# A change to a kernel

A Trainium2 kernel in raw Bass. Each change is traced through the code before it is run; then its result is given, and at the end why.

## The inputs

From the reference program:

~~~python
kernel_name = 'mk_conv_seq_d1_conv_nhwc256_a1ae2d'
~~~

The reference program's inputs, by name, type and shape:

~~~text
x: float32 [8, 80, 80, 256]
L0_conv_decay_h: float32 [8, 80, 80]
L0_conv_decay_w: float32 [8, 80, 80]
L0_conv_qkv_w: float32 [256, 768]
L0_conv_qkv_b: float32 [768]
L0_conv_proj_w: float32 [256, 256]
L0_conv_proj_b: float32 [256]
L0_conv_ln1_g: float32 [256]
L0_conv_ln1_b: float32 [256]
L0_conv_ln2_g: float32 [256]
L0_conv_ln2_b: float32 [256]
L0_conv_ffn_w1: float32 [256, 512]
L0_conv_ffn_b1: float32 [512]
L0_conv_ffn_w2: float32 [512, 256]
L0_conv_ffn_b2: float32 [256]
L0_conv_gamma: float32 [256]
~~~

## The kernel

This version passes the check below. Parts that the changes do not touch are left out, as marked.

~~~python
from contextlib import ExitStack
import concourse.bass as bass
from concourse import mybir
ALU = mybir.AluOpType
ACT = mybir.ActivationFunctionType
F32 = mybir.dt.float32
F32R = mybir.dt.float32r
I32 = mybir.dt.int32
ds = bass.ds
P = 128
HEADS = 8
EPS = 1e-5
RSQRT_SEED = float(0x5F3759DF)
NEWTON_STEPS = 3
def shifted(unit, k):
    half, par = unit
    return half + (par + k) // 2, (par + k) % 2
def index(unit):
    return 2 * unit[0] + unit[1]
def one_slot(slot, s, count):
    slot((s // 2, s % 2), lambda k: 0 <= s + k < count)
def run_slots(eng, slot, count, back, ahead, start=None, stop=None):
    start = -ahead if start is None else start
    stop = count + back if stop is None else stop
    first = max(back + back % 2, start + start % 2)
    last = (count - ahead) // 2 * 2
    for s in range(start, first):
        one_slot(slot, s, count)
    with eng.Fori(first // 2, last // 2) as half:
        for par in range(2):
            slot((half, par), lambda k: True)
    for s in range(last, stop):
        one_slot(slot, s, count)
def run_images(eng, image, images):
    with eng.Fori(0, images - 1) as b:
        image(b, True)
    image(images - 1, False)
def build(nc, x, decay_h, decay_w, qkv_w, qkv_b, proj_w, proj_b, ln1_g, ln1_b, ln2_g, ln2_b,
          ffn_w1, ffn_b1, ffn_w2, ffn_b2, gamma, v_rows, out):
    B, H, W, C = x.shape
    assert H == W and C == 2 * P and H % 8 == 0
    N = H * W
    KC = C // P
    HD = C // HEADS
    HG = HEADS // KC
    FF = ffn_w1.shape[1]
    KF = FF // P
    T = 2
    STRIP = T * P
    STRIPS = N // STRIP
    LINES = 4
    CH = LINES * W
    CHUNKS = H // LINES
    ROWS, COLS = 1, 0
    COMBOS = [(g, d) for g in range(KC) for d in (ROWS, COLS)]
    CHUNKS_IMG = len(COMBOS) * CHUNKS
    assert N % STRIP == 0 and CHUNKS % 2 == 0 and HD == 32
    with ExitStack() as ctx:
        def sb(name, shape, dt=F32):
            return ctx.enter_context(nc.sbuf_tensor(name, shape, dt))
        def sem(name):
            return ctx.enter_context(nc.semaphore(name))
        img = sb("img", [P, 3 * KC - 1, N])
        ret, q_img, k_img = img[:, 0:KC], img[:, KC - 1:2 * KC - 1], img[:, 2 * KC - 1:3 * KC - 1]
        def strip_buffers(region, n):
            w = 2 * T * C
            return [region[:, i * w:(i + 1) * w].rearrange("p (u t c) -> p u t c", u=2, t=T) for i in range(n)]
        x_first, norm_first, v_stage = strip_buffers(img[:, 0], 3)
        x_second, norm_second, x_mid, y_stage = strip_buffers(k_img[:, 0], 4)
        act_f = k_img[:, 0, 8 * T * C:8 * T * C + KF * STRIP].rearrange("p (k n) -> p k n", k=KF)
        w_qkv = sb("w_qkv", [P, 2, KC, 3 * C], F32R)
        w_proj = sb("w_proj", [P, 2, KC, C], F32R)
        w_up = sb("w_up", [P, 2, KC, FF], F32R)
        w_down = sb("w_down", [P, 2, KF, C], F32R)
        h_t = sb("h_t", [P, 2, 2, KC, STRIP], F32R)
        ret_t = sb("ret_t", [P, 2, KC, STRIP], F32R)
        act_t = sb("act_t", [P, 2, KF, STRIP], F32R)
        decay = sb("decay", [H, 2, KC, HG * H])
        ident = sb("ident", [P, P])
        v_bias = sb("v_bias", [P, C])
        proj_bias = sb("proj_bias", [P, C])
        down_bias = sb("down_bias", [P, C])
        qk_bias = sb("qk_bias", [P, 2 * KC])
        up_bias = sb("up_bias", [P, KF])
        q_blocks = sb("q_blocks", [P, 2, HG, CH])
        k_chunk = sb("k_chunk", [P, 2, CH])
        v_chunk = sb("v_chunk", [H, 2, LINES, P])
        probs = sb("probs", [H, LINES, HG * H])
        bn = sb("bn", [P, 2, T, 6])
        mean_var = sb("mean_var", [P, 2, T, 2])
        var_eps = sb("var_eps", [P, 2, T])
        neg_half = sb("neg_half", [P, 2, T])
        rstd = sb("rstd", [P, 2, T])
        newton = sb("newton", [P, 2, T])
        shift = sb("shift", [P, 2, T])
        bank = [ctx.enter_context(nc.psum_tensor(f"bank{i}", [P, 512], F32)) for i in range(8)]
        t_bank = bank[0:2]
        q_bank, k_bank, v_bank = (bank[2], bank[4]), (bank[3], bank[5]), bank[6:8]
        proj_bank, up_bank, down_bank = bank[6:8], bank[2:4], bank[4:6]
        s_bank, o_bank = bank[0:4], bank[4:6]
        w_in, dw_in = sem("w_in"), sem("dw_in")
        ident_clear, ident_done = sem("ident_clear"), sem("ident_done")
        setup_v, setup_pe, setup_ready = sem("setup_v"), sem("setup_pe"), sem("setup_ready")
        setup_link = sem("setup_link")
        xa_in = [sem(f"xa_in{u}") for u in range(2)]
        xc_in = [sem(f"xc_in{u}") for u in range(2)]
        bn_done, mv_done, ve_done = sem("bn_done"), sem("mv_done"), sem("ve_done")
        bn_seen = sem("bn_seen")
        newton_step, shift_done = sem("newton_step"), sem("shift_done")
        norm1_done, norm2_done, t_done, hi_done, lo_done = sem("norm1_done"), sem("norm2_done"), sem("t_done"), sem("hi_done"), sem("lo_done")
        q_done, k_done, v_done = sem("q_done"), sem("k_done"), sem("v_done")
        qk_stored, v_copied, v_staged = sem("qk_stored"), sem("v_copied"), sem("v_staged")
        v_out = [sem(f"v_out{u}") for u in range(2)]
        v_in = [sem(f"v_in{u}") for u in range(2)]
        chunk_ready, scores_done, probs_done = sem("chunk_ready"), sem("scores_done"), sem("probs_done")
        pv_done, o_taken = sem("pv_done"), sem("o_taken")
        xb_done, ret_hi, ret_lo, proj_done = sem("xb_done"), sem("ret_hi"), sem("ret_lo"), sem("proj_done")
        mid_done, base_done = sem("mid_done"), sem("base_done")
        up_done, gelu_done, act_hi = sem("up_done"), sem("gelu_done"), sem("act_hi")
        act_lo = [sem(f"act_lo{u}") for u in range(2)]
        down_done, final_done = sem("down_done"), sem("final_done")
        y_out = [sem(f"y_out{u}") for u in range(2)]
        def strip_no(b, s):
            return b * STRIPS + index(s)
        def ln_no(b, phase, s):
            return b * 2 * STRIPS + phase * STRIPS + index(s)
        def chunk_no(b, m, c):
            return b * CHUNKS_IMG + m * CHUNKS + index(c)
        def landed(b, s):
            return (b * ((STRIPS + 1 - s[1]) // 2) + s[0] + 1) * 16
        def all_landed(b, par):
            return (b + 1) * ((STRIPS + 1 - par) // 2) * 16
# ... lines 133 to 135 left out
        def dram_strip(view, b, s):
            return view[ds(strip_no(b, s), 1)].rearrange("s p t c -> p (s t) c")
        def tokens(img, s):
            return img[:, :, ds(index(s) * STRIP, STRIP)]
        def lines(img, g, d, c):
            if d:
                return img[:, g, ds(index(c) * CH, CH)].rearrange("p (l n) -> p l n", l=LINES)
            return img[:, g].rearrange("p (h w) -> p w h", w=W)[:, ds(index(c) * LINES, LINES)]
        raw_q = q_img.rearrange("p k n -> p (k n)")
        at = [0]
        def staging(rows, n):
            at[0] += n
            return raw_q[:rows, at[0] - n:at[0]]
# ... lines 149 to 156 left out
        g1, b1, g2, b2 = (staging(P, KC) for _ in range(4))
        raw_qk_bias, raw_up_bias = staging(P, 2 * KC), staging(P, KF)
        def low_act(eng, b, s, half):
            ks = slice(half * KF // 2, (half + 1) * KF // 2)
            eng.wait_ge(act_hi, 2 * strip_no(b, s) + half + 1)
            eng.tensor_tensor(act_t[:, 1, ks], act_f[:, ks], act_t[:, 0, ks].bitcast(F32),
                              ALU.subtract).then_inc(act_lo[half], 1)
        block = ctx.enter_context(nc.Block())
        @block.sync
        def _(sp):
            def by_chunk(v, k):
                return v.rearrange("(k p) -> p k", k=k)
            for dst, src in ((raw_qkv, qkv_w.rearrange("(k p) n -> p k n", p=P)),
                             (raw_proj, proj_w.rearrange("(k p) n -> p k n", p=P)),
# ... lines 171 to 179 left out
                             (gamma_row, gamma.partition_broadcast(P))):
                sp.dma_start(dst, src, allow_slow_non_contiguous=True).then_inc(w_in, 16)
            for d, src in enumerate((decay_h, decay_w)):
                sp.dma_start(raw_decay[:, d], src.rearrange("e q k -> q e k")).then_inc(dw_in, 16)
            def load_first(b, s, inside):
                if inside(2):
                    sp.wait_ge(norm1_done, strip_no(b, shifted(s, 2)) + 1)
                u = shifted(s, 4)
                sp.dma_start(x_first[:, u[1]], dram_strip(x_tok, b, u)).then_inc(xa_in[u[1]], 16)
            def image(b, more):
                def load_v(m, c):
                    g, d = COMBOS[m]
                    v_img = v_rows[ds(b, 1), :, :, g * P:(g + 1) * P].rearrange("b h w c -> (b h) w c")
                    span = ds(index(c) * LINES, LINES)
                    src = v_img[span].rearrange("l p c -> p l c") if d == ROWS else v_img[:, span]
                    sp.dma_start(v_chunk[:, c[1]], src).then_inc(v_in[c[1]], 16)
                def stage_v(s, inside):
                    if inside(4):
                        load_first(b, s, inside)
                    if inside(0) and not inside(1):
                        sp.wait_ge(v_out[0], landed(b, (1, 0)))
                        sp.wait_ge(v_out[1], landed(b, (0, 1)))
                        for c in range(2):
                            load_v(0, (0, c))
                    if inside(0):
                        sp.wait_ge(v_staged, strip_no(b, s) + 1)
                        sp.dma_start(dram_strip(v_tok, b, s), v_stage[:, s[1]]).then_inc(v_out[s[1]], 16)
                run_slots(sp, stage_v, STRIPS, 0, 4, start=0)
                for u in range(2):
                    sp.wait_ge(v_out[u], all_landed(b, u))
                for m in range(len(COMBOS)):
                    def slot(c, inside, m=m):
                        if inside(0) and (m or inside(-2)):
                            sp.wait_ge(pv_done, (chunk_no(b, m, c) - 1) * LINES)
                            load_v(m, c)
                    run_slots(sp, slot, CHUNKS, 4, 0)
                    if m == KC:
                        sp.wait_ge(chunk_ready, b * CHUNKS_IMG + 2 * CHUNKS)
                        for u in range(2):
                            sp.dma_start(x_second[:, u], dram_strip(x_tok, b, (0, u))).then_inc(xc_in[u], 16)
                def second_pass(s, inside):
                    if inside(2) and inside(0):
                        sp.wait_ge(mid_done, strip_no(b, s) + 1)
                        u = shifted(s, 2)
                        sp.dma_start(x_second[:, u[1]], dram_strip(x_tok, b, u)).then_inc(xc_in[u[1]], 16)
                    if inside(-2):
                        u = shifted(s, -2)
                        sp.wait_ge(final_done, strip_no(b, u) + 1)
                        sp.dma_start(dram_strip(y_tok, b, u), y_stage[:, u[1]]).then_inc(y_out[u[1]], 16)
                def next_image(slots):
                    for i in slots:
                        one_slot(lambda s, inside: load_first(b + 1, s, inside), i, STRIPS)
                run_slots(sp, second_pass, STRIPS, 2, 2, stop=STRIPS - 1)
                if more:
                    sp.wait_ge(ret_lo, (b + 1) * STRIPS)
                    next_image((-4, -3))
                one_slot(second_pass, STRIPS - 1, STRIPS)
                one_slot(second_pass, STRIPS, STRIPS)
                if more:
                    next_image((-2, -1))
                one_slot(second_pass, STRIPS + 1, STRIPS)
# ... lines 241 to 243 left out
            for u in range(2):
                sp.wait_ge(y_out[u], all_landed(B - 1, u))
        @block.gpsimd
        def _(pool):
            pool.memset(ident[:, :], 0.0).then_inc(ident_clear, 1)
            pool.wait_ge(ident_clear, 1)
            pool.affine_select(out=ident[:, :], in_=ident[:, :], compare_op=ALU.not_equal, fill=1.0,
                               base=0, pattern=[[-1, P]], channel_multiplier=1).then_inc(ident_done, 1)
            def add_row(dst, src, row):
                return pool.tensor_tensor(dst, src, row[:, :].unsqueeze(1).broadcast_to([P, T, C]), ALU.add)
            pool.wait_ge(setup_ready, 1)
            def image(b, more):
                def first_pass(s, inside):
                    pool.wait_ge(v_copied, strip_no(b, s) + 1)
                    add_row(v_stage[:, s[1]], v_stage[:, s[1]], v_bias).then_inc(v_staged, 1)
                run_slots(pool, first_pass, STRIPS, 0, 0)
                def second_pass(s, inside):
                    if inside(1):
                        u = shifted(s, 1)
                        pool.wait_ge(xc_in[u[1]], landed(b, u))
                        add_row(x_second[:, u[1]], x_second[:, u[1]], proj_bias).then_inc(xb_done, 1)
                        pool.wait_ge(ret_hi, strip_no(b, u) + 1)
                        pool.tensor_tensor(ret_t[:, 1], tokens(ret, u), ret_t[:, 0].bitcast(F32),
                                           ALU.subtract).then_inc(ret_lo, 1)
                    if inside(-1):
                        low_act(pool, b, shifted(s, -1), 0)
                    if inside(0):
                        pool.wait_ge(mid_done, strip_no(b, s) + 1)
                        if inside(-2):
                            pool.wait_ge(y_out[s[1]], landed(b, s) - 16)
                        add_row(y_stage[:, s[1]], x_mid[:, s[1]], down_bias).then_inc(base_done, 1)
                run_slots(pool, second_pass, STRIPS, 2, 1)
            run_images(pool, image, B)
        @block.tensor
        def _(pe):
# ... lines 279 to 297 left out
            def transposes(par, x_norm):
                for k in range(KC):
                    for t in range(T):
                        last = pe.transpose(t_bank[par][:, k * STRIP + t * P:k * STRIP + (t + 1) * P],
                                            x_norm[:, par, t, k * P:(k + 1) * P], ident[:, :])
                last.then_inc(t_done, 1)
            def split_product(o, left, right, chunks):
                terms = [(k, a, c) for k in range(chunks) for a, c in ((0, 0), (0, 1), (1, 0))]
                for i, (k, a, c) in enumerate(terms):
                    last = pe.matmul(o, left(a, k), right(c, k), start=(i == 0), stop=(i == len(terms) - 1))
                return last
            def first_pass(b, s, inside):
                if inside(1):
                    u = shifted(s, 1)
                    pe.wait_ge(norm1_done, strip_no(b, u) + 1)
                    transposes(u[1], norm_first)
                if inside(0):
                    pe.wait_ge(lo_done, ln_no(b, 0, s) + 1)
                    if inside(-2):
                        pe.wait_ge(qk_stored, strip_no(b, s) - 1)
                        pe.wait_ge(v_copied, strip_no(b, s) - 1)
                    h = h_t[:, s[1]]
                    for dst, col, signal in ((q_bank, 0, q_done), (k_bank, C, k_done)):
                        for g in range(KC):
                            n = col + g * P
                            last = split_product(dst[s[1]][:, g * STRIP:(g + 1) * STRIP],
                                                 lambda a, k: w_qkv[:, a, k, n:n + P],
                                                 lambda c, k: h[:, c, k, :], KC)
                        last.then_inc(signal, 1)
                    for t in range(T):
                        last = split_product(v_bank[s[1]][:, t * C:(t + 1) * C],
                                             lambda a, k: h[:, a, k, t * P:(t + 1) * P],
                                             lambda c, k: w_qkv[:, c, k, 2 * C:3 * C], KC)
                    last.then_inc(v_done, 1)
            def image(b, more):
                run_slots(pe, lambda s, inside: first_pass(b, s, inside), STRIPS, 2, 1, start=1)
                pe.wait_ge(qk_stored, (b + 1) * STRIPS)
                PAIR = 2 * LINES
                def scores(half, j):
                    c, l = (half + j // PAIR, j % PAIR // LINES), j % LINES
                    if l == 0:
                        pe.wait_ge(chunk_ready, b * CHUNKS_IMG + index(c) + 1)
                    pe.matmul(s_bank[l][:H, 0:HG * H], k_chunk[:, c[1], l * H:(l + 1) * H],
                              q_blocks[:, c[1], :, l * H:(l + 1) * H],
                              start=True, stop=True).then_inc(scores_done, 1)
                def values(half, j, first):
                    c, l = (half, j // LINES), j % LINES
                    n = b * CHUNKS_IMG + index(c)
                    if l == 0:
                        pe.wait_ge(v_in[c[1]], (b * (CHUNKS_IMG // 2) + half + 1) * 16)
                        if not first:
                            pe.wait_ge(o_taken, n - 1)
                    pe.wait_ge(probs_done, n * LINES + l + 1)
                    for e in range(HG):
                        last = pe.matmul(o_bank[c[1]][e * HD:(e + 1) * HD, l * H:(l + 1) * H],
                                         v_chunk[:, c[1], l, e * HD:(e + 1) * HD],
                                         probs[:, l, e * H:(e + 1) * H], start=True, stop=True,
                                         skip_group_check=True)
                    last.then_inc(pv_done, 1)
                LEAD = 2
                def pair(half, first=False, final=False):
                    for j in range(PAIR):
                        if not final or j + LEAD < PAIR:
                            scores(half, j + LEAD)
                        values(half, j, first)
                for j in range(LEAD):
                    scores(0, j)
                pair(0, first=True)
                with pe.Fori(1, CHUNKS_IMG // 2 - 1) as half:
                    pair(half)
                pair(CHUNKS_IMG // 2 - 1, final=True)
                def down(u, bank_used):
                    if bank_used:
                        pe.wait_ge(final_done, strip_no(b, u) - 1)
                    for half in range(2):
                        pe.wait_ge(act_lo[half], strip_no(b, u) + 1)
                        for t in range(T):
                            for k in range(half * KF // 2, (half + 1) * KF // 2):
                                for a, c in ((0, 0), (0, 1), (1, 0)):
                                    last = pe.matmul(down_bank[u[1]][:, t * C:(t + 1) * C],
                                                     act_t[:, a, k, t * P:(t + 1) * P], w_down[:, c, k, :],
                                                     start=(t == 0 and k == 0 and (a, c) == (0, 0)),
                                                     stop=(k == KF - 1 and (a, c) == (1, 0)),
                                                     skip_group_check=True)
                    last.then_inc(down_done, 1)
                def second_pass(s, inside):
                    if inside(0):
                        pe.wait_ge(ret_lo, strip_no(b, s) + 1)
                        for t in range(T):
                            last = split_product(proj_bank[s[1]][:, t * C:(t + 1) * C],
                                                 lambda a, k: ret_t[:, a, k, t * P:(t + 1) * P],
                                                 lambda c, k: w_proj[:, c, k, :], KC)
                        last.then_inc(proj_done, 1)
                    if inside(-1):
                        u = shifted(s, -1)
                        pe.wait_ge(norm2_done, strip_no(b, u) + 1)
                        transposes(u[1], norm_second)
                    if inside(-2):
                        down(shifted(s, -2), inside(-4))
                    if inside(-1):
                        u = shifted(s, -1)
                        pe.wait_ge(lo_done, ln_no(b, 1, u) + 1)
                        for n in range(KF):
                            last = split_product(up_bank[n // 2][:, n % 2 * STRIP:(n % 2 + 1) * STRIP],
                                                 lambda a, k: w_up[:, a, k, n * P:(n + 1) * P],
                                                 lambda c, k: h_t[:, u[1], c, k, :], KC)
                            if n % 2:
                                last.then_inc(up_done, 1)
# ... lines 406 to 417 left out
        def _(act):
            act.wait_ge(setup_ready, 1)
            def high_part(n, par):
                act.wait_ge(t_done, n + 1)
                act.activation(h_t[:, par, 0], t_bank[par][:, :].rearrange("p (k n) -> p k n", k=KC),
                               ACT.Copy).then_inc(hi_done, 1)
            def normalise_first(b, s):
                par = s[1]
                act.wait_ge(shift_done, strip_no(b, s) + 1)
                for t in range(T):
                    last = act.activation(norm_first[:, par, t], x_first[:, par, t], ACT.Identity,
                                          bias=shift[:, par, t:t + 1], scale=rstd[:, par, t:t + 1])
                last.then_inc(norm1_done, 1)
            def image(b, more):
                def prepare(m, c, first=False):
                    g, d = COMBOS[m]
                    if not first:
                        act.wait_ge(scores_done, (chunk_no(b, m, c) - 1) * LINES)
                    act.activation(k_chunk[:, c[1]].rearrange("p (l n) -> p l n", l=LINES),
                                   lines(k_img, g, d, c), ACT.Copy)
                    for e in range(HG):
                        rows = slice(e * HD, (e + 1) * HD)
                        last = act.activation(q_blocks[rows, c[1], e].rearrange("p (l n) -> p l n", l=LINES),
                                              lines(q_img, g, d, c)[rows], ACT.Copy)
                    last.then_inc(chunk_ready, 1)
                def first_pass(s, inside):
                    if inside(1):
                        u = shifted(s, 1)
                        high_part(ln_no(b, 0, u), u[1])
                    if inside(2):
                        normalise_first(b, shifted(s, 2))
                    if inside(0) and not inside(1):
                        act.wait_ge(qk_stored, b * STRIPS + CH // STRIP + 1)
                        prepare(0, (0, 0), first=True)
                    if inside(0):
                        for dst, src, signal, o in ((q_img, q_bank, q_done, 0), (k_img, k_bank, k_done, KC)):
                            act.wait_ge(signal, strip_no(b, s) + 1)
                            for g in range(KC):
                                last = act.activation(dst[:, g, ds(index(s) * STRIP, STRIP)],
                                                      src[s[1]][:, g * STRIP:(g + 1) * STRIP],
                                                      ACT.Identity, bias=qk_bias[:, o + g:o + g + 1])
                        last.then_inc(qk_stored, 1)
                        act.wait_ge(v_done, strip_no(b, s) + 1)
                        if inside(-2):
                            act.wait_ge(v_out[s[1]], landed(b, s) - 16)
                        act.activation(v_stage[:, s[1]], v_bank[s[1]][:, :].rearrange("p (t c) -> p t c", t=T),
                                       ACT.Copy).then_inc(v_copied, 1)
                run_slots(act, first_pass, STRIPS, 2, 2, start=0)
                act.wait_ge(qk_stored, (b + 1) * STRIPS)
                def store_rows(m, c):
                    act.wait_ge(pv_done, (chunk_no(b, m, c) + 1) * LINES)
                    act.activation(ret[:, COMBOS[m][0], ds(index(c) * CH, CH)], o_bank[c[1]][:, 0:CH],
                                   ACT.Copy).then_inc(o_taken, 1)
                for m, (g, d) in enumerate(COMBOS):
                    def slot(c, inside, m=m, d=d):
                        if inside(0) and inside(1):
                            prepare(m, shifted(c, 1), first=(m == 0 and not inside(-1)))
                        elif inside(0) and m + 1 < len(COMBOS):
                            prepare(m + 1, (0, 0))
                        if inside(-1) and d == ROWS:
                            store_rows(m, shifted(c, -1))
                    run_slots(act, slot, CHUNKS, 1, 1)
                act.wait_ge(o_taken, (b + 1) * CHUNKS_IMG)
                def second_pass(s, inside):
                    if inside(-1):
                        u = shifted(s, -1)
                        high_part(ln_no(b, 1, u), u[1])
                    if inside(1):
                        u = shifted(s, 1)
                        if inside(0):
                            act.wait_ge(proj_done, strip_no(b, u))
                        act.activation(ret_t[:, 0], tokens(ret, u), ACT.Copy).then_inc(ret_hi, 1)
                    if more and inside(-1) and not inside(0):
                        for u in range(2):
                            normalise_first(b + 1, (0, u))
                    if inside(-1):
                        n = strip_no(b, shifted(s, -1))
                        for half in range(2):
                            ks = range(half * KF // 2, (half + 1) * KF // 2)
                            act.wait_ge(up_done, 2 * n + half + 1)
                            for i, k in enumerate(ks):
                                last = act.activation(act_f[:, k], up_bank[half][:, i * STRIP:(i + 1) * STRIP],
                                                      ACT.Gelu, bias=up_bias[:, k:k + 1])
                            last.then_inc(gelu_done, 1)
                            act.wait_ge(gelu_done, 2 * n + half + 1)
                            act.activation(act_t[:, 0, ks[0]:ks[-1] + 1], act_f[:, ks[0]:ks[-1] + 1],
                                           ACT.Copy).then_inc(act_hi, 1)
                run_slots(act, second_pass, STRIPS, 1, 1)
                if more:
# ... lines 507 to 509 left out
            high_part(0, 0)
            run_images(act, image, B)
        @block.vector
        def _(dve):
            links = [0]
            def link(ins):
                links[0] += 1
                ins.then_inc(setup_link, 1)
                dve.wait_ge(setup_link, links[0])
            dve.memset(q_blocks[:, :, :, :], 0.0)
            dve.wait_ge(ident_done, 1)
            dve.wait_ge(w_in, 14 * 16)
            for k in range(KC):
                last = dve.tensor_scalar(ln1_b_cols[:, k, :], ident[:, :], 0.0, b1[:, k:k + 1], ALU.mult, ALU.add)
            last.then_inc(setup_v, 1)
            for raw, w, gain in ((raw_qkv, w_qkv, g1), (raw_up, w_up, g2)):
# ... lines 526 to 540 left out
            dve.tensor_tensor(up_bias[:, :], bank[4][:, 2 * KC:2 * KC + KF], raw_up_bias, ALU.add)
            dve.tensor_tensor(v_bias[:, :], bank[5][:, 0:C], v_bias[:, :], ALU.add).then_inc(setup_ready, 1)
            dve.wait_ge(setup_ready, 1)
            def statistics(n, par, src):
# ... lines 545 to 559 left out
                for _ in range(NEWTON_STEPS):
                    for step in (lambda: dve.tensor_tensor(t, y, y, ALU.mult),
# ... lines 562 to 564 left out
                        dve.wait_ge(newton_step, n * (3 * NEWTON_STEPS + 1) + done)
                        step().then_inc(newton_step, 1)
                        done += 1
            def statistics_first(b, s):
                n, par = ln_no(b, 0, s), s[1]
                dve.wait_ge(xa_in[par], landed(b, s))
                statistics(n, par, x_first[:, par])
                dve.wait_ge(newton_step, (n + 1) * (3 * NEWTON_STEPS + 1))
                dve.scalar_tensor_tensor(out=shift[:, par], in0=mean_var[:, par, :, 0], scalar=-1.0,
                                         in1=rstd[:, par], op0=ALU.mult, op1=ALU.mult).then_inc(shift_done, 1)
            def normalise(n, par, src, x_norm):
                dve.wait_ge(newton_step, (n + 1) * (3 * NEWTON_STEPS + 1))
                for t in range(T):
                    last = dve.tensor_scalar(x_norm[:, par, t], src[:, t], mean_var[:, par, t, 0:1],
                                             rstd[:, par, t:t + 1], ALU.subtract, ALU.mult)
                last.then_inc(norm2_done, 1)
            def low_part(n, par):
                dve.wait_ge(hi_done, n + 1)
                dve.tensor_tensor(h_t[:, par, 1], t_bank[par][:, :].rearrange("p (k n) -> p k n", k=KC),
                                  h_t[:, par, 0].bitcast(F32), ALU.subtract).then_inc(lo_done, 1)
            def first_pass(b, s, inside):
                if inside(1):
                    u = shifted(s, 1)
                    low_part(ln_no(b, 0, u), u[1])
                if inside(3):
                    statistics_first(b, shifted(s, 3))
            def image(b, more):
                run_slots(dve, lambda s, inside: first_pass(b, s, inside), STRIPS, 0, 3, start=1)
                def add_columns(m, c):
                    g = COMBOS[m][0]
                    dve.wait_ge(pv_done, (chunk_no(b, m, c) + 1) * LINES)
                    dve.tensor_tensor(lines(ret, g, COLS, c),
                                      o_bank[c[1]][:, 0:CH].rearrange("p (l n) -> p l n", l=LINES),
                                      lines(ret, g, COLS, c), ALU.add).then_inc(o_taken, 1)
                LAST = ((CHUNKS - 1) // 2, (CHUNKS - 1) % 2)
                for m, (g, d) in enumerate(COMBOS):
                    def slot(c, inside, m=m, g=g, d=d):
                        if not inside(0):
                            return
                        n = chunk_no(b, m, c)
                        for l in range(LINES):
                            if l == LINES // 2:
                                if inside(-1) and d == COLS:
                                    if not inside(-2):
                                        dve.wait_ge(o_taken, b * CHUNKS_IMG + m * CHUNKS)
                                    add_columns(m, shifted(c, -1))
                                elif not inside(-1) and m and d == ROWS:
                                    add_columns(m - 1, LAST)
                            dve.wait_ge(scores_done, n * LINES + l + 1)
                            if m or inside(-1):
                                dve.wait_ge(pv_done, n * LINES + l + 1 - LINES)
                            dve.tensor_tensor(probs[:, l], s_bank[l][:H, 0:HG * H], decay[:, d, g],
                                              ALU.mult).then_inc(probs_done, 1)
                    run_slots(dve, slot, CHUNKS, 2, 0)
                add_columns(len(COMBOS) - 1, LAST)
                def final_sum(u):
                    dve.wait_ge(down_done, strip_no(b, u) + 1)
                    dve.wait_ge(base_done, strip_no(b, u) + 1)
                    dve.tensor_tensor(y_stage[:, u[1]], down_bank[u[1]][:, :].rearrange("p (t c) -> p t c", t=T),
                                      y_stage[:, u[1]], ALU.add).then_inc(final_done, 1)
                def second_pass(s, inside):
                    if inside(-2):
                        low_act(dve, b, shifted(s, -2), 1)
                    if inside(0):
                        n = strip_no(b, s)
                        dve.wait_ge(proj_done, n + 1)
                        dve.wait_ge(xb_done, n + 1)
                        if inside(-2):
                            dve.wait_ge(base_done, n - 1)
                        dve.tensor_tensor(x_mid[:, s[1]], proj_bank[s[1]][:, :].rearrange("p (t c) -> p t c", t=T),
                                          x_second[:, s[1]], ALU.add).then_inc(mid_done, 1)
                    if inside(-1):
                        u = shifted(s, -1)
                        low_part(ln_no(b, 1, u), u[1])
                    if inside(0):
                        dve.wait_ge(mid_done, strip_no(b, s) + 1)
                        statistics(ln_no(b, 1, s), s[1], x_mid[:, s[1]])
                        normalise(ln_no(b, 1, s), s[1], x_mid[:, s[1]], norm_second)
                    if inside(-2):
                        final_sum(shifted(s, -2))
# ... lines 645 to 661 left out
NAMES = ("x", "L0_conv_decay_h", "L0_conv_decay_w", "L0_conv_qkv_w", "L0_conv_qkv_b", "L0_conv_proj_w",
         "L0_conv_proj_b", "L0_conv_ln1_g", "L0_conv_ln1_b", "L0_conv_ln2_g", "L0_conv_ln2_b",
         "L0_conv_ffn_w1", "L0_conv_ffn_b1", "L0_conv_ffn_w2", "L0_conv_ffn_b2", "L0_conv_gamma")
def kernel(**inputs):
# ... lines 666 to 670 left out
    for name in NAMES:
        a = np.ascontiguousarray(inputs[name])
        arrays[f"in_{name}"] = a
        args.append(nc.dram_tensor(f"in_{name}", a.shape, F32, kind="ExternalInput").ap())
    shape = inputs["x"].shape
    v_rows = nc.dram_tensor("v_rows", shape, F32, kind="Internal").ap()
    out = nc.dram_tensor("out", shape, F32, kind="ExternalOutput").ap()
# ... lines 678 to 681 left out
~~~

## The check

Each version is built for the chip and then run in the instruction-level simulator with its race detector on. The run must end, and the outputs must be finite and agree with the reference within bounds. A version can fail by a data race, a semaphore race, a deadlock, NaN or inf, wrong values, a read of memory that it has not written, or a refusal by the build. The simulator fills memory that was never written with NaN and refuses most reads of bytes that still belong to an earlier tile.

## Change 1, to the kernel above

~~~diff
--- before.py
+++ after.py
@@ -54,6 +54,9 @@
     ROWS, COLS = 1, 0
     COMBOS = [(g, d) for g in range(KC) for d in (ROWS, COLS)]
     CHUNKS_IMG = len(COMBOS) * CHUNKS
+    PAIR = 2
+    PAIRS = LINES // PAIR
+    POOL_HEADS = HG // 2
     assert N % STRIP == 0 and CHUNKS % 2 == 0 and HD == 32
     with ExitStack() as ctx:
         def sb(name, shape, dt=F32):
@@ -61,6 +64,7 @@
         def sem(name):
             return ctx.enter_context(nc.semaphore(name))
         img = sb("img", [P, 3 * KC - 1, N])
+        img_end = nc.sbuf_base
         ret, q_img, k_img = img[:, 0:KC], img[:, KC - 1:2 * KC - 1], img[:, 2 * KC - 1:3 * KC - 1]
         def strip_buffers(region, n):
             w = 2 * T * C
@@ -73,8 +77,10 @@
         w_up = sb("w_up", [P, 2, KC, FF], F32R)
         w_down = sb("w_down", [P, 2, KF, C], F32R)
         h_t = sb("h_t", [P, 2, 2, KC, STRIP], F32R)
-        ret_t = sb("ret_t", [P, 2, KC, STRIP], F32R)
-        act_t = sb("act_t", [P, 2, KF, STRIP], F32R)
+        q1_end = img_end - (2 * KC - 1) * N * 4
+        ret_t = nc.alloc_sbuf_tensor_at("ret_t", [P, 2, KC, STRIP], F32R, offset=q1_end - 2 * KC * STRIP * 4)
+        act_t = nc.alloc_sbuf_tensor_at("act_t", [P, 2, KF, STRIP], F32R,
+                                        offset=q1_end - 2 * (KC + KF) * STRIP * 4)
         decay = sb("decay", [H, 2, KC, HG * H])
         ident = sb("ident", [P, P])
         v_bias = sb("v_bias", [P, C])
@@ -82,8 +88,8 @@
         down_bias = sb("down_bias", [P, C])
         qk_bias = sb("qk_bias", [P, 2 * KC])
         up_bias = sb("up_bias", [P, KF])
-        q_blocks = sb("q_blocks", [P, 2, HG, CH])
-        k_chunk = sb("k_chunk", [P, 2, CH])
+        q_blocks = sb("q_blocks", [P, 2, 2, HG, CH], F32R)
+        k_chunk = sb("k_chunk", [P, 2, 2, CH], F32R)
         v_chunk = sb("v_chunk", [H, 2, LINES, P])
         probs = sb("probs", [H, LINES, HG * H])
         bn = sb("bn", [P, 2, T, 6])
@@ -93,11 +99,13 @@
         rstd = sb("rstd", [P, 2, T])
         newton = sb("newton", [P, 2, T])
         shift = sb("shift", [P, 2, T])
-        bank = [ctx.enter_context(nc.psum_tensor(f"bank{i}", [P, 512], F32)) for i in range(8)]
+        scores_all = ctx.enter_context(nc.psum_tensor("scores_all", [P, LINES, 512], F32))
+        bank = [scores_all[:, i] for i in range(LINES)]
+        bank += [ctx.enter_context(nc.psum_tensor(f"bank{i}", [P, 512], F32)) for i in range(LINES, 8)]
         t_bank = bank[0:2]
         q_bank, k_bank, v_bank = (bank[2], bank[4]), (bank[3], bank[5]), bank[6:8]
         proj_bank, up_bank, down_bank = bank[6:8], bank[2:4], bank[4:6]
-        s_bank, o_bank = bank[0:4], bank[4:6]
+        o_bank = bank[4:6]
         w_in, dw_in = sem("w_in"), sem("dw_in")
         ident_clear, ident_done = sem("ident_clear"), sem("ident_done")
         setup_v, setup_pe, setup_ready = sem("setup_v"), sem("setup_pe"), sem("setup_ready")
@@ -112,7 +120,9 @@
         qk_stored, v_copied, v_staged = sem("qk_stored"), sem("v_copied"), sem("v_staged")
         v_out = [sem(f"v_out{u}") for u in range(2)]
         v_in = [sem(f"v_in{u}") for u in range(2)]
-        chunk_ready, scores_done, probs_done = sem("chunk_ready"), sem("scores_done"), sem("probs_done")
+        part_hi = sem("part_hi")
+        low_pool, low_dve = sem("low_pool"), sem("low_dve")
+        scores_done, probs_done = sem("scores_done"), sem("probs_done")
         pv_done, o_taken = sem("pv_done"), sem("o_taken")
         xb_done, ret_hi, ret_lo, proj_done = sem("xb_done"), sem("ret_hi"), sem("ret_lo"), sem("proj_done")
         mid_done, base_done = sem("mid_done"), sem("base_done")
@@ -161,6 +171,16 @@
             eng.wait_ge(act_hi, 2 * strip_no(b, s) + half + 1)
             eng.tensor_tensor(act_t[:, 1, ks], act_f[:, ks], act_t[:, 0, ks].bitcast(F32),
                               ALU.subtract).then_inc(act_lo[half], 1)
+        def low_q(eng, b, m, c, heads, step):
+            g, d = COMBOS[m]
+            for e in heads:
+                rows = slice(e * HD, (e + 1) * HD)
+                eng.wait_ge(part_hi, chunk_no(b, m, c) * (1 + HG) + 2 + e)
+                step(eng.tensor_tensor(
+                    q_blocks[rows, c[1], 1, e].rearrange("p (l n) -> p l n", l=LINES),
+                    lines(q_img, g, d, c)[rows],
+                    q_blocks[rows, c[1], 0, e].bitcast(F32).rearrange("p (l n) -> p l n", l=LINES),
+                    ALU.subtract), e)
         block = ctx.enter_context(nc.Block())
         @block.sync
         def _(sp):
@@ -210,11 +230,11 @@
                 for m in range(len(COMBOS)):
                     def slot(c, inside, m=m):
                         if inside(0) and (m or inside(-2)):
-                            sp.wait_ge(pv_done, (chunk_no(b, m, c) - 1) * LINES)
+                            sp.wait_ge(pv_done, (chunk_no(b, m, c) - 1) * PAIRS)
                             load_v(m, c)
                     run_slots(sp, slot, CHUNKS, 4, 0)
                     if m == KC:
-                        sp.wait_ge(chunk_ready, b * CHUNKS_IMG + 2 * CHUNKS)
+                        sp.wait_ge(low_pool, (b * CHUNKS_IMG + 2 * CHUNKS) * (1 + POOL_HEADS))
                         for u in range(2):
                             sp.dma_start(x_second[:, u], dram_strip(x_tok, b, (0, u))).then_inc(xc_in[u], 16)
                 def second_pass(s, inside):
@@ -257,6 +277,23 @@
                     pool.wait_ge(v_copied, strip_no(b, s) + 1)
                     add_row(v_stage[:, s[1]], v_stage[:, s[1]], v_bias).then_inc(v_staged, 1)
                 run_slots(pool, first_pass, STRIPS, 0, 0)
+                for m, (g, d) in enumerate(COMBOS):
+                    def low_parts(c, inside, m=m, g=g, d=d):
+                        n = chunk_no(b, m, c)
+                        def step(ins, e):
+                            ins.then_inc(low_pool, 1)
+                            if e + 1 < POOL_HEADS:
+                                pool.wait_ge(low_pool, n * (1 + POOL_HEADS) + 2 + e)
+                        pool.wait_ge(part_hi, n * (1 + HG) + 1)
+                        if m or inside(-1):
+                            pool.wait_ge(low_pool, n * (1 + POOL_HEADS))
+                        step(pool.tensor_tensor(k_chunk[:, c[1], 1].rearrange("p (l n) -> p l n", l=LINES),
+                                           lines(k_img, g, d, c),
+                                           k_chunk[:, c[1], 0].bitcast(F32).rearrange("p (l n) -> p l n", l=LINES),
+                                           ALU.subtract), -1)
+                        low_q(pool, b, m, c, range(POOL_HEADS), step)
+                    run_slots(pool, low_parts, CHUNKS, 0, 0)
+                pool.wait_ge(low_pool, (b + 1) * CHUNKS_IMG * (1 + POOL_HEADS))
                 def second_pass(s, inside):
                     if inside(1):
                         u = shifted(s, 1)
@@ -332,40 +369,41 @@
             def image(b, more):
                 run_slots(pe, lambda s, inside: first_pass(b, s, inside), STRIPS, 2, 1, start=1)
                 pe.wait_ge(qk_stored, (b + 1) * STRIPS)
-                PAIR = 2 * LINES
                 def scores(half, j):
-                    c, l = (half + j // PAIR, j % PAIR // LINES), j % LINES
-                    if l == 0:
-                        pe.wait_ge(chunk_ready, b * CHUNKS_IMG + index(c) + 1)
-                    pe.matmul(s_bank[l][:H, 0:HG * H], k_chunk[:, c[1], l * H:(l + 1) * H],
-                              q_blocks[:, c[1], :, l * H:(l + 1) * H],
-                              start=True, stop=True).then_inc(scores_done, 1)
+                    c, p = (half + j // (2 * PAIRS), j % (2 * PAIRS) // PAIRS), j % PAIRS
+                    if p == 0:
+                        pe.wait_ge(low_pool, (b * CHUNKS_IMG + index(c) + 1) * (1 + POOL_HEADS))
+                        pe.wait_ge(low_dve, (b * CHUNKS_IMG + index(c) + 1) * (HG - POOL_HEADS))
+                    for l in range(p * PAIR, (p + 1) * PAIR):
+                        last = split_product(scores_all[:H, l, 0:HG * H],
+                                             lambda a, k: k_chunk[:, c[1], a, l * H:(l + 1) * H],
+                                             lambda a, k: q_blocks[:, c[1], a, :, l * H:(l + 1) * H], 1)
+                    last.then_inc(scores_done, 1)
                 def values(half, j, first):
-                    c, l = (half, j // LINES), j % LINES
+                    c, p = (half, j // PAIRS), j % PAIRS
                     n = b * CHUNKS_IMG + index(c)
-                    if l == 0:
+                    if p == 0:
                         pe.wait_ge(v_in[c[1]], (b * (CHUNKS_IMG // 2) + half + 1) * 16)
                         if not first:
                             pe.wait_ge(o_taken, n - 1)
-                    pe.wait_ge(probs_done, n * LINES + l + 1)
-                    for e in range(HG):
-                        last = pe.matmul(o_bank[c[1]][e * HD:(e + 1) * HD, l * H:(l + 1) * H],
-                                         v_chunk[:, c[1], l, e * HD:(e + 1) * HD],
-                                         probs[:, l, e * H:(e + 1) * H], start=True, stop=True,
-                                         skip_group_check=True)
+                    pe.wait_ge(probs_done, n * PAIRS + p + 1)
+                    for l in range(p * PAIR, (p + 1) * PAIR):
+                        for e in range(HG):
+                            last = pe.matmul(o_bank[c[1]][e * HD:(e + 1) * HD, l * H:(l + 1) * H],
+                                             v_chunk[:, c[1], l, e * HD:(e + 1) * HD],
+                                             probs[:, l, e * H:(e + 1) * H], start=True, stop=True,
+                                             skip_group_check=True)
                     last.then_inc(pv_done, 1)
-                LEAD = 2
-                def pair(half, first=False, final=False):
-                    for j in range(PAIR):
-                        if not final or j + LEAD < PAIR:
-                            scores(half, j + LEAD)
+                def two_chunks(half, first=False, final=False):
+                    for j in range(2 * PAIRS):
+                        if not final or j + 1 < 2 * PAIRS:
+                            scores(half, j + 1)
                         values(half, j, first)
-                for j in range(LEAD):
-                    scores(0, j)
-                pair(0, first=True)
+                scores(0, 0)
+                two_chunks(0, first=True)
                 with pe.Fori(1, CHUNKS_IMG // 2 - 1) as half:
-                    pair(half)
-                pair(CHUNKS_IMG // 2 - 1, final=True)
+                    two_chunks(half)
+                two_chunks(CHUNKS_IMG // 2 - 1, final=True)
                 def down(u, bank_used):
                     if bank_used:
                         pe.wait_ge(final_done, strip_no(b, u) - 1)
@@ -432,14 +470,13 @@
                 def prepare(m, c, first=False):
                     g, d = COMBOS[m]
                     if not first:
-                        act.wait_ge(scores_done, (chunk_no(b, m, c) - 1) * LINES)
-                    act.activation(k_chunk[:, c[1]].rearrange("p (l n) -> p l n", l=LINES),
-                                   lines(k_img, g, d, c), ACT.Copy)
+                        act.wait_ge(scores_done, (chunk_no(b, m, c) - 1) * PAIRS)
+                    act.activation(k_chunk[:, c[1], 0].rearrange("p (l n) -> p l n", l=LINES),
+                                   lines(k_img, g, d, c), ACT.Copy).then_inc(part_hi, 1)
                     for e in range(HG):
                         rows = slice(e * HD, (e + 1) * HD)
-                        last = act.activation(q_blocks[rows, c[1], e].rearrange("p (l n) -> p l n", l=LINES),
-                                              lines(q_img, g, d, c)[rows], ACT.Copy)
-                    last.then_inc(chunk_ready, 1)
+                        act.activation(q_blocks[rows, c[1], 0, e].rearrange("p (l n) -> p l n", l=LINES),
+                                       lines(q_img, g, d, c)[rows], ACT.Copy).then_inc(part_hi, 1)
                 def first_pass(s, inside):
                     if inside(1):
                         u = shifted(s, 1)
@@ -465,7 +502,7 @@
                 run_slots(act, first_pass, STRIPS, 2, 2, start=0)
                 act.wait_ge(qk_stored, (b + 1) * STRIPS)
                 def store_rows(m, c):
-                    act.wait_ge(pv_done, (chunk_no(b, m, c) + 1) * LINES)
+                    act.wait_ge(pv_done, (chunk_no(b, m, c) + 1) * PAIRS)
                     act.activation(ret[:, COMBOS[m][0], ds(index(c) * CH, CH)], o_bank[c[1]][:, 0:CH],
                                    ACT.Copy).then_inc(o_taken, 1)
                 for m, (g, d) in enumerate(COMBOS):
@@ -475,8 +512,10 @@
                         elif inside(0) and m + 1 < len(COMBOS):
                             prepare(m + 1, (0, 0))
                         if inside(-1) and d == ROWS:
+                            if m and not inside(-2):
+                                act.wait_ge(o_taken, b * CHUNKS_IMG + m * CHUNKS)
                             store_rows(m, shifted(c, -1))
-                    run_slots(act, slot, CHUNKS, 1, 1)
+                    run_slots(act, slot, CHUNKS, 2, 1, start=0, stop=CHUNKS + 1)
                 act.wait_ge(o_taken, (b + 1) * CHUNKS_IMG)
                 def second_pass(s, inside):
                     if inside(-1):
@@ -516,7 +555,7 @@
                 links[0] += 1
                 ins.then_inc(setup_link, 1)
                 dve.wait_ge(setup_link, links[0])
-            dve.memset(q_blocks[:, :, :, :], 0.0)
+            dve.memset(q_blocks[:, :, :, :, :].bitcast(F32), 0.0)
             dve.wait_ge(ident_done, 1)
             dve.wait_ge(w_in, 14 * 16)
             for k in range(KC):
@@ -592,30 +631,37 @@
                 run_slots(dve, lambda s, inside: first_pass(b, s, inside), STRIPS, 0, 3, start=1)
                 def add_columns(m, c):
                     g = COMBOS[m][0]
-                    dve.wait_ge(pv_done, (chunk_no(b, m, c) + 1) * LINES)
+                    dve.wait_ge(pv_done, (chunk_no(b, m, c) + 1) * PAIRS)
                     dve.tensor_tensor(lines(ret, g, COLS, c),
                                       o_bank[c[1]][:, 0:CH].rearrange("p (l n) -> p l n", l=LINES),
                                       lines(ret, g, COLS, c), ALU.add).then_inc(o_taken, 1)
+                def low_parts(m, c):
+                    low_q(dve, b, m, c, range(POOL_HEADS, HG), lambda ins, e: ins.then_inc(low_dve, 1))
                 LAST = ((CHUNKS - 1) // 2, (CHUNKS - 1) % 2)
+                low_parts(0, (0, 0))
                 for m, (g, d) in enumerate(COMBOS):
                     def slot(c, inside, m=m, g=g, d=d):
-                        if not inside(0):
-                            return
                         n = chunk_no(b, m, c)
-                        for l in range(LINES):
-                            if l == LINES // 2:
-                                if inside(-1) and d == COLS:
-                                    if not inside(-2):
-                                        dve.wait_ge(o_taken, b * CHUNKS_IMG + m * CHUNKS)
-                                    add_columns(m, shifted(c, -1))
-                                elif not inside(-1) and m and d == ROWS:
-                                    add_columns(m - 1, LAST)
-                            dve.wait_ge(scores_done, n * LINES + l + 1)
+                        for p in range(PAIRS):
+                            dve.wait_ge(scores_done, n * PAIRS + p + 1)
                             if m or inside(-1):
-                                dve.wait_ge(pv_done, n * LINES + l + 1 - LINES)
-                            dve.tensor_tensor(probs[:, l], s_bank[l][:H, 0:HG * H], decay[:, d, g],
+                                dve.wait_ge(pv_done, (n - 1) * PAIRS + p + 1)
+                            pair = slice(p * PAIR, (p + 1) * PAIR)
+                            dve.tensor_tensor(probs[:, pair], scores_all[:H, pair, 0:HG * H],
+                                              decay[:, d, g].unsqueeze(1).broadcast_to([H, PAIR, HG * H]),
                                               ALU.mult).then_inc(probs_done, 1)
-                    run_slots(dve, slot, CHUNKS, 2, 0)
+                            if p == 0:
+                                if inside(1):
+                                    low_parts(m, shifted(c, 1))
+                                elif m + 1 < len(COMBOS):
+                                    low_parts(m + 1, (0, 0))
+                        if inside(-1) and d == COLS:
+                            if not inside(-2):
+                                dve.wait_ge(o_taken, b * CHUNKS_IMG + m * CHUNKS)
+                            add_columns(m, shifted(c, -1))
+                        elif not inside(-1) and m and d == ROWS:
+                            add_columns(m - 1, LAST)
+                    run_slots(dve, slot, CHUNKS, 2, 1, start=0, stop=CHUNKS)
                 add_columns(len(COMBOS) - 1, LAST)
                 def final_sum(u):
                     dve.wait_ge(down_done, strip_no(b, u) + 1)
~~~

### Trace

1. The diff, in order.
 - Constants PAIR=2, PAIRS=2, POOL_HEADS=2; `img_end = nc.sbuf_base` taken just after `img`.
 - `ret_t` and `act_t` leave their own bytes for fixed offsets below `q1_end`, inside `img`.
 - `q_blocks` and `k_chunk` gain a high/low axis and become F32R.
 - Banks 0-3 become one tensor, `scores_all`.
 - `chunk_ready` gives way to `part_hi`, `low_pool`, `low_dve`; `low_q` is new.
 - sync: thresholds change to PAIRS and `low_pool`.
 - Pool: a low-part loop is added.
 - PE: three-term scores, per-pair signals, lead of one pair.
 - ACT: `part_hi` per piece, one added `o_taken` wait.
 - DVE: pair-wide multiply, `low_parts`, `add_columns` moved.

2. Sizes. `up_bank[n // 2]` with two banks gives KF=4, so FF=512. HEADS=8 and C=256 give KC=2, HG=4, HD=32. `act_f` occupies elements 4096 to 5119 of a plane, so N is at least 5120. N%256==0 with H%8==0 makes H a multiple of 16. H=80 gives N=6400, STRIPS=25, CHUNKS=20, CH=320. H=96 would need 184320 bytes for `img` alone and overflow with the weights. H=80 is the size traced.

3. Is there space? img 128000, w_qkv 12288, w_proj 4096, w_up 8192, w_down 8192, h_t 8192, decay 5120, ident 512, three rows of biases 3072, small biases 32, q_blocks 20480, k_chunk 5120, v_chunk 4096, probs 5120, statistics 208. The sum is 212720, against about 208 KiB usable by the Trainium skill's SBUF figure (224 KiB less 16 KiB). It fits narrowly before padding, whose granule is not shown; 32-byte granules add 112 bytes and still fit.

4. PE/DVE hand-offs in PSUM. `scores(half, j + 1)` for pair 0 of chunk n+1 follows `values` for pair 0 of chunk n on PE, which waited `probs_done >= n * PAIRS + 1`. So banks 0 and 1 have been read by DVE before being rewritten. For pair 1 the same holds one position later. DVE reads one PSUM input and one SBUF input, which is legal. The three terms of one group run start to stop in one bank before the next group begins there.

5. Does `low_pool` count correctly? Each chunk gives 1+2=3 increments. For n=0, the K step gives 1; head 0 gives 2, after which Pool waits for 2; head 1 gives 3. PE needs 3. The last chunk, n=79, brings 240, which equals `CHUNKS_IMG * 3`. `part_hi` gives 5 per chunk, head e waiting for 5n+2+e. `low_dve` gives 2 per chunk. The counts agree.

6. Can the chunk loop stall? ACT prepares chunk n+1 after `scores_done >= 2n`, that is, chunk n-1 scored. DVE's `low_parts` for n+1 runs after its first multiply of chunk n, and PE reaches chunk n+1's scores only after `values` of pair 0. `values` for chunk n needs `o_taken >= n-1`, supplied by the end of DVE slot n-1 or by ACT's `store_rows`. No cycle appears. `sp.wait_ge(low_pool, 120)` before overwriting K plane 0 covers Pool's reads, and Pool's own waits on `part_hi` cover ACT's.

7. Where do `ret_t` and `act_t` land? `img` has 5 planes of 25600 bytes: `ret` is planes 0-1, `q_img` planes 1-2, `k_img` planes 3-4. With S as the start of `img`, the base after the allocation is S+128000. `q1_end = img_end - (2 * KC - 1) * N * 4` = S+128000-76800 = S+51200. That is the end of plane 1, whereas the end of `q_img[:, 1]` (plane 2) is S+76800. Plane 1 is `q_img[:, 0]`, but also `ret[:, 1]`. `ret_t` takes S+47104 to S+51200, and `act_t` takes S+38912 to S+47104.

8. Is `ret[:, 1]` dead when they are written? In the second pass ACT reads `tokens(ret, u)` over both planes, and Pool reads it again in `tokens(ret, u), ret_t[:, 0].bitcast(F32)`, for u from 0 to 24. One strip is 1024 bytes per plane. Plane 1 starts at S+25600, so `act_t[:, 0]` covers ret strips 13-16, `act_t[:, 1]` covers 17-20, and `ret_t` covers 21-24. ACT's write of `ret_t[:, 0]` for strip 0 already replaces unread strips 21 and 22. ACT's first `act_hi` write replaces 13-16. The retention results for group 1 are destroyed before use.

9. Are these extra accesses ordered? Take ret strip 13. ACT slot 12 copies `tokens(ret, 13)` into `ret_t[:, 0]` and increments `ret_hi` to 14 in image 0. Pool then waits `ret_hi >= 14` and reads `tokens(ret, 13)` for the subtraction, signalling `ret_lo`=14. Meanwhile ACT goes on in slot 12 to GELU of strip 11: it waits `up_done >= 23`, then `gelu_done`, and writes `act_t[:, 0, 0:2]`, the bytes of ret strips 13 and 14 in plane 1. PE supplies that `up_done` in its slot 12, where its retention wait is `ret_lo >= 13`, for strip 12. Nothing between demands `ret_lo >= 14`. Thus Pool's read of strip 13 and ACT's write to the same bytes have no ordering edge.

10. Could the older waits cover it otherwise? DVE's x_mid and `norm2_done` for strip 11 precede that `up_done`; they need `xb_done` through strip 11. Pool's `low_act` and `base_done` items on the route to `down(10)` belong to earlier Pool slots: `low_act` for strip 10 is in Pool slot 11, before the strip-13 subtraction in slot 12. None covers that subtraction. A similar gap stands at strip 19: ACT's copy waits `proj_done` for strip 18, while DVE's `low_act` for strip 16 writes `act_t[:, 1, 2:4]` (ret strips 19, 20) after `act_hi` alone.

11. Remaining places. The memset bitcast covers all of `q_blocks`, so off-diagonal low blocks hold zeros. The added ACT wait on `o_taken` for m=2 has its supplier in `add_columns(m - 1, LAST)` at the end of DVE's first slot of m=2; ACT's preparation of the next chunk comes before that wait. This one is satisfied.

12. Weighing. The attention loop hands off soundly. The alias offset is one plane too low and lies on live `ret` data. Values would be wrong on any schedule, but that shows only when outputs are compared; the unordered Pool read against the ACT write at slot 12 exists structurally and the race detector meets it during the run. A data race is the forecast, with wrong values the alternative. The residual doubts are the meaning of `sbuf_base` and the tight space.

Verdict before the run: it fails with a data race (chance of passing: 8 in 100).

### Result

The version read memory that it had not written, or went out of bounds.

~~~text
RuntimeError: Attempt to read data for sbuf tensor img (id: 6) accessed memory that's potentially conflicting with
  - act_t_50 (line 82, 
~~~

## Trying a fix

Steps 7 and 8 found it: `img` is the refused read's tensor, and `act_t` the one placed on live `ret[:, 1]`. The message is cut after line 82. The offset must subtract the KC planes of `k_img`; no other printed place repeats the slip.

~~~diff
--- before.py
+++ after.py
@@ -78,5 +78,5 @@
         w_down = sb("w_down", [P, 2, KF, C], F32R)
         h_t = sb("h_t", [P, 2, 2, KC, STRIP], F32R)
-        q1_end = img_end - (2 * KC - 1) * N * 4
+        q1_end = img_end - KC * N * 4
         ret_t = nc.alloc_sbuf_tensor_at("ret_t", [P, 2, KC, STRIP], F32R, offset=q1_end - 2 * KC * STRIP * 4)
         act_t = nc.alloc_sbuf_tensor_at("act_t", [P, 2, KF, STRIP], F32R,
~~~

With KC planes subtracted, both tensors end where `q_img[:, 1]` ends, clear of `ret` and `k_img`. ACT's `o_taken` wait follows every attention read of that plane, and the next image's Q stores over the bytes of `ret_t` and `act_t` follow PE's last `down` through `q_done`. No space is added. The risks left are the tight allocation, the meaning of `sbuf_base`, and a fault in the new attention loop that the early stop hid; the printed counts there agree. Chance of passing: 86 in 100.

The patched version passed the check.

The run confirms that `q1_end = img_end - KC * N * 4` clears the refused read and that the check finds no fault in the new attention loop; the patched version was not run on a chip. The patch cures the fault and gives up no part of the change. "both tensors end where `q_img[:, 1]` ends" is false: `ret_t` ends there, `act_t` at the start of `ret_t`.

## Why change 1 failed

The deciding rule is in the check: most reads of bytes that still belong to an earlier tile are refused. Before the change `ret_t` and `act_t` came from `sb` and had bytes of their own, so no write to them could reach `ret`.

In the patched version they share bytes with `q_img[:, 1]`, which is dead by then: ACT waits for `o_taken` of all chunks before its second pass. On a chip the code as printed would put GELU output where retention results are still needed, so values would be wrong (not run).

The trace in hindsight. Steps 7 and 8 found the fault and the bytes that each tensor covers. One sentence of step 8 is false: "ACT's first `act_hi` write replaces 13-16." That write takes `ks` 0-1 only and replaces strips 13 and 14, as step 9 has it; the second `act_hi` write replaces 15 and 16. Step 8's last sentence is also too wide, since only strips 13-24 of group 1 are overwritten.

Step 12 went wrong with "but that shows only when outputs are compared" and with "the race detector meets it during the run": the run stopped at a refused read. The step assumed that the checker sees an alias only as values or as a race. The check refuses most reads of bytes that belong to another tile, and `ret_t` and `act_t` are separate tensors placed over `img` by `alloc_sbuf_tensor_at`.

ACT writes `act_t[:, 0]` many slots before its own `act.activation(ret_t[:, 0], tokens(ret, u), ACT.Copy)` at u=13. That conflict needs no particular schedule. It also precedes the Pool read of step 9, which waits on the `ret_hi` of that same copy. The certain fault comes first, so a refused read should have been the forecast.

The races of steps 9 and 10 follow from the printed waits, but no run shows them. The patched version has neither, because its `ret_t` and `act_t` lie outside planes 0-1.

To carry over. When a tensor is placed at a fixed offset over another, work out which bytes lie under it and whether any view of those bytes (here `ret` and `q_img` share plane 1) is read after the new tensor is written and before those bytes are written again through the old one. In this simulator most such reads under the old name are refused before outputs are compared.
